# A change to a kernel

A Trainium2 kernel in raw Bass. Each change is traced through the code before it is run; then its result is given, and at the end why.

## The inputs

From the reference program:

~~~python
kernel_name = 'mk_metaformer_d1_conv_nchw384_r2_755444'
~~~

The reference program's inputs, by name, type and shape:

~~~text
x: float32 [16, 192, 32, 32]
L0_conv_weight: float32 [192, 1, 7, 7]
L0_ffn_W1: float32 [768, 192]
L0_ffn_b1: float32 [768]
L0_ffn_W2: float32 [192, 768]
L0_ffn_b2: float32 [192]
~~~

## The kernel

This version passes the check below.

~~~python
import concourse.bass as bass
from concourse import mybir
from contextlib import ExitStack
F32 = mybir.dt.float32
F16 = mybir.dt.float16
ALU = mybir.AluOpType
ACT = mybir.ActivationFunctionType
AX = mybir.AxisListType
P = 128
B, C, H, W = 16, 192, 32, 32
PIX = H * W
HID = 4 * C
KS, PAD = 7, 3
GROUPS = 5
C1 = C - P
HALF = PIX // 2
QTR = HALF // 2
RB = 4
NB = H // RB
NN = B * NB
PAIRS = B // 2
SG = 16
NSG = C // SG
BLK = NN * SG
CG = 4
NCG = C // CG
UW = 64
NQ = 3 * RB
WW = CG * NQ * W
KW = CG // 2 * KS * W
KP = 8
XSC = 16.0
QB, QEPS = 128.0, 1e-5
CLIP = 127.99999237060547
MT = HID // P
RP1 = HID // GROUPS // 3
RP2 = C // GROUPS
FT = (B // GROUPS * GROUPS) * 2
GT = FT // GROUPS
OW = HALF + QTR
WTN = (3 * HID + MT * C) // 2
PREP = 14
ARENA = 52480
YR, Y2R = 9, 8
YC = 3
KEPT = 4
LAGA = GT
LAGH = LAGA + 1
LAG2 = LAGH + 1
LAGE = LAG2 + 1
LAGF = LAGE + GT
VBLK = {k: (0, 1, 2, 3, 8, 9, 10) if k < PAIRS - 2 else tuple(range(9)) for k in range(PAIRS)}
BATCH = ((0, 2), (2, 6), (6, 10), (10, 15))
BSTEP = (-2, -1, 0, 1)
FREED = {3: 2, 4: 3, 5: 3, 6: 4, 7: 4, 8: 4}
PNORM = range(1, 8)
THIRD, FOURTH = 5, 26
BUFS = [(0, 1, 0, 1, 0, 2)[u] if u <= THIRD else (1, 0, 2)[u % 3] if u < FOURTH else (3, 2, 1, 0)[(u - FOURTH) % 4]
        for u in range(NCG)]
ROOM = {THIRD: 3, FOURTH: 23}
HA, HL, LP = 2, 4, 3
LAST = FT - LAGH
ORDER = {False: (*range(HA, MT), *range(HA)), True: (*range(LP, MT), *range(LP))}
def build(nc, x, cw, w1, b1, w2, b2, out):
    ctx = ExitStack()
    with ctx:
        arena = ctx.enter_context(nc.sbuf_tensor("arena", [P, ARENA], F32))
        def view(at, words, dt=F32):
            v = arena[:, at:at + words]
            return v if dt == F32 else v.bitcast(dt)
        def sb(name, shape, dt=F32):
            return ctx.enter_context(nc.sbuf_tensor(name, shape, dt))
        def sem(name):
            return ctx.enter_context(nc.semaphore(name))
        kz_d = nc.dram_tensor("kz_d", (NCG, W, CG * KS * W), F32).ap()
        park_d = nc.dram_tensor("park_d", (2 * (B - KEPT), P, RB * C), F32).ap()
        X1 = view(0, NN * C).rearrange("p (n c) -> p n c", n=NN)
        XB = NN * C
        XN = view(XB, C * NN).rearrange("p (c n) -> p c n", c=C)
        R = XB + C * NN
        PW = 3 * PIX
        nat = [view(at, PW).rearrange("p (s n) -> p s n", s=3) for at in (XB - 2 * NB * C, R)]
        KX = view(2 * 2 * NB * C, W * KW)[0:2 * NCG].rearrange("p (w s a u) -> p w s a u", w=W, s=CG // 2, a=KS)
        spare = XB + WW + WTN + GROUPS * (3 * C + HID)
        wb_at = [R, R + WW, XB, spare]
        assert WW <= NN * CG * ROOM[THIRD] and spare + WW <= XB + NN * CG * ROOM[FOURTH]
        WF = [view(at, WW) for at in wb_at]
        WB = [w.rearrange("p (c d m) -> p d c m", d=3, c=CG) for w in WF]
        at = XB + WW
        WT = view(at, WTN)
        W1A, W1M, W1Q = [WT[:, i * HID // 2:(i + 1) * HID // 2].bitcast(F16) for i in range(3)]
        W2T = WT[:, 3 * HID // 2:WTN].bitcast(F16).rearrange("p (m c) -> p m c", m=MT)
        at += WTN
        w1w = view(at, GROUPS * 3 * C).rearrange("p (g n) -> p g n", g=GROUPS)
        at += GROUPS * 3 * C
        w2w = view(at, GROUPS * HID).rearrange("p (g n) -> p g n", g=GROUPS)
        assert at + GROUPS * HID <= XB + 6 * BLK
        w1s = [w1w[:, g, 0:3 * C // 2].bitcast(F16).rearrange("p (r c) -> p r c", r=3) for g in range(GROUPS)]
        w2s = [w2w[:, g, 0:HID // 2].bitcast(F16).rearrange("p (m f) -> p m f", m=MT) for g in range(GROUPS)]
        TT = view(XB, 2 * 3 * HALF // 2, F16).rearrange("p (r k n) -> p r k n", r=2, k=3)
        assert 3 * HALF <= WW
        at = XB + WW + WTN
        TN = view(at, 2 * RB * C).rearrange("p (r j c) -> p r j c", r=2, j=RB)
        at += 2 * RB * C
        Y2 = view(at, Y2R * OW).rearrange("p (r n) -> p r n", r=Y2R)
        ST2 = view(at, 5 * NB * 6).rearrange("p (n k) -> p n k", n=5 * NB)
        DF2 = view(at + 5 * NB * 6, 5 * NB)
        at += Y2R * OW
        XL = [view(at + i * C * RB, C * RB).rearrange("p (n c) -> p n c", n=RB) for i in range(3)]
        at += 3 * C * RB
        XF = [view(at + i * C * RB, C * RB).rearrange("p (n c) -> p n c", n=RB) for i in range(2)]
        at += 2 * C * RB
        HI = view(at, MT * HALF, F16).rearrange("p (r m n) -> p r m n", r=2, m=MT)
        SA = view(at, NN * 6).rearrange("p (n k) -> p n k", n=NN)
        assert at + NN * 6 <= XB + 8 * BLK and at >= XB + 4 * BLK
        at += MT * HALF
        YB = at
        at = ARENA - P - P // 2
        assert YB + YC * MT * HALF <= at and R + PW <= at and R + 2 * WW <= at
        ones, ident = view(at, P), view(at + P, P // 2, F16)
        KK = 2 * KS * KS
        kraw, kacc = [view(7 * 2 * NB * C - (2 - k) * KK, KK)[0:2 * NCG].rearrange("p (s a b) -> p s a b", s=CG // 2, a=KS)
                      for k in range(2)]
        identf = sb("identf", [P, P])
        b1s = sb("b1s", [P, MT])
        b2s = sb("b2s", [P, 2])
        eps = sb("eps", [P, 2])
        ST = sb("ST", [P, 2 * NB, 6])
        DF = sb("DF", [P, 2 * NB])
        SM = sb("SM", [P, NN])
        VR = sb("VR", [P, NN])
        wsum = sb("wsum", [P, 2 * GROUPS])
        wmean = sb("wmean", [P, 2 * GROUPS])
        am = sb("am", [P, GT])
        am2 = sb("am2", [P, GT])
        gm = sb("gm", [P, 10])
        gs = sb("gs", [P, 2])
        bank = [ctx.enter_context(nc.psum_tensor(f"bank{i}", [P, 512], F32)) for i in range(8)]
        cps = bank[0:4]
        t1a = bank[4][:, 0:480].bitcast(F16)
        t1b = bank[5][:, 0:480].bitcast(F16)
        t2 = [bank[2 + m // 3][:, (m % 3) * 96:(m % 3) * 96 + 95].bitcast(F16).rearrange("p (g q) -> p g q", g=GROUPS)
              for m in range(MT)]
        m1p = bank[0:2]
        m2a, m2b = bank[2], bank[3]
        tA, tB = bank[4], bank[5]
        xA, xB = bank[6], bank[7]
        row = xB[0:1, QTR:QTR + P]
        top = [xB[:, QTR + P + k:QTR + P + k + 1] for k in range(2)]
        consts = sem("consts"); zeroed = sem("zeroed"); ld_k = sem("ld_k"); ker_step = sem("ker_step")
        st_ker = [sem(f"st_ker{i}") for i in range(W // KP)]
        ld_x = [sem(f"ld_x{i}") for i in range(2)]
        tr1 = sem("tr1"); ev_x = sem("ev_x")
        bn = sem("bn"); mom = sem("mom"); bnA = sem("bnA"); mixA = sem("mixA"); mix = sem("mix"); vsum = sem("vsum"); var = sem("var")
        sd = sem("sd"); rs = sem("rs"); nm = sem("nm")
        xnA = sem("xnA"); xnV = sem("xnV"); blank = sem("blank")
        ld_wb = [sem(f"ld_wb{i}") for i in range(4)]
        conv = sem("conv"); cev = sem("cev")
        ld_w = sem("ld_w"); ld_b = sem("ld_b"); bias_step = sem("bias_step")
        prep_sum = sem("prep_sum"); prep_tot = sem("prep_tot"); prep_mean = sem("prep_mean")
        prep_sign = sem("prep_sign"); prep_t = sem("prep_t"); prep_done = sem("prep_done")
        st_pk = [sem(f"st_pk{k}") for k in range(PAIRS)]; ld_l = [sem(f"ld_l{i}") for i in range(3)]; ld_f = [sem(f"ld_f{i}") for i in range(2)]
        tnv = sem("tnv"); trP = sem("trP"); trQ = sem("trQ"); thi = sem("thi"); tlo = sem("tlo")
        mm1 = sem("mm1"); ev1 = sem("ev1"); amx = sem("amx")
        gmx = sem("gmx"); gall = sem("gall"); gsc_t = sem("gsc_t"); gsc = sem("gsc")
        gelu = sem("gelu"); hiA = sem("hiA"); hiV = sem("hiV"); lo2 = sem("lo2"); lo2v = sem("lo2v")
        mm2 = [sem("mm2a"), sem("mm2b")]; ev2 = sem("ev2"); amx2 = sem("amx2")
        gmx2 = sem("gmx2"); gtr = [sem(f"gtr{i}") for i in range(2)]; gone = [sem(f"gone{i}") for i in range(2)]; gall2 = sem("gall2"); gsc2_t = sem("gsc2_t"); gsc2 = sem("gsc2")
        xps = sem("xps"); xpl = sem("xpl"); ld_g = [sem(f"ld_g{i}") for i in range(GT - 1)]; fin = sem("fin"); f15 = sem("f15")
        st_o = [sem(f"st_o{i}") for i in range(Y2R)]; st_f15 = sem("st_f15")
        block = ctx.enter_context(nc.Block())
        def x1half(h, parked):
            return X1[:, RB * h:RB * h + RB, :] if parked is None or h < 2 * KEPT else parked
        def yslot(u):
            r = u % YR
            at = YB + r * MT * HALF if r < YC else KEPT * NB * C + (r - YC) * MT * HALF
            return view(at, MT * HALF).rearrange("p (g n) -> p g n", n=QTR)
        def low_half(u, m0, m1):
            y = yslot(u)[:, 2 * m0:2 * m1, :].bitcast(F16)
            return y.rearrange("p g (n e) -> p g n e", e=2)[:, :, :, 0]
        def hib(u, m0, m1):
            return HI[:, u % 2, m0:m1, :].rearrange("p m (h n) -> p (m h) n", n=QTR)
        def ha(u):
            return HL if u >= LAST else HA
        def lows(u):
            return 2 * (u + 1) if u < LAST else 2 * LAST + u + 1 - LAST
        early = list(range(FT - GT + 1, FT))
        at = XB + WW + WTN
        XE = [*XL, *(view(at + i * RB * C, RB * C).rearrange("p (n c) -> p n c", n=RB) for i in range(2))]
        turned = {v: pair for v, pair in zip(early, ((bank[0], bank[1]), (tA, tB), (m2a, m2b), (xA, xB), (bank[0], bank[1])))}
        def turn(u):
            return turned.get(u, (xA, xB))
        def conv_out_parts(g):
            return X1[:, :, g * CG:(g + 1) * CG], cps[g % 4][:, :].rearrange("p (c n) -> p n c", c=CG)
        def uses(u):
            return BUFS[:u + 1].count(BUFS[u])
        def user_before(u):
            return max((k for k in range(u) if BUFS[k] == BUFS[u]), default=-1)
        def mean1(k):
            return SM[:, 2 * NB * (k % 3):2 * NB * (k % 3 + 1)]
        def var1(k):
            return VR[:, 2 * NB * (k % 3):2 * NB * (k % 3 + 1)]
        KER_STEPS = 8 + W + 1
        def unit_pieces(k):
            return [i for i in range(W // KP) if i * KP * KW < (k - 1) * 2 * NB * C and (i + 1) * KP * KW > (k - 2) * 2 * NB * C]
        def batch_of(i):
            return next(k for k, (a, z) in enumerate(BATCH) if a <= i < z)
        def taken(i):
            return batch_of(i) + 1
        def load_bands(q, u, rows):
            q.wait_ge(blank, 1 if u < THIRD else 2 if u < FOURTH else 3)
            if user_before(u) >= 0:
                q.wait_ge(conv, user_before(u) + 1)
            for r in rows:
                dst = WF[BUFS[u]][r * W:(r + 1) * W].rearrange("p (c q) -> p c q", c=CG)
                q.dma_start(dst[:, :, (r + 1) * W:(r + 1 + KS) * W], kz_d[u].rearrange("w (c q) -> w c q", c=CG)) \
                    .then_inc(ld_wb[BUFS[u]], 16)
        def store_upper(q, u, slot, done):
            for e in range(2):
                at = u % 2 * HALF + e * QTR
                q.dma_start(out[u // 2, P:C, at:at + QTR], Y2[e * C1:(e + 1) * C1, slot, HALF:OW]).then_inc(done, 16)
        @block.sync
        def _(sp):
            for h in range(2):
                sp.dma_start(kraw[h * NCG:(h + 1) * NCG], cw.rearrange("(g h s) o a b -> h g (s o) a b", h=2, s=CG // 2)[h]) \
                    .then_inc(ld_k, 16)
            def load_x(k):
                t = nat[k % 2]
                sp.dma_start(t[:, 0:2, :], x[2 * k:2 * k + 2, 0:P, :].rearrange("b c n -> c b n")).then_inc(ld_x[k % 2], 16)
                for e in range(2):
                    sp.dma_start(t[e * C1:(e + 1) * C1, 2, :], x[2 * k + e, P:C, :]).then_inc(ld_x[k % 2], 16)
            load_x(0)
            load_x(1)
            for k in range(2, PAIRS):
                i = k - 2
                if i < W // KP:
                    sp.wait_ge(ker_step, 8 + KP * (i + 1))
                    for h in range(2):
                        sp.dma_start(kz_d[:, KP * i:KP * (i + 1), h * KW:(h + 1) * KW],
                                     KX[h * NCG:(h + 1) * NCG, KP * i:KP * (i + 1)].rearrange("p w s a u -> p w (s a u)")) \
                            .then_inc(st_ker[i], 16)
                sp.wait_ge(tr1, NB * (k - 1))
                load_x(k)
            for done in st_ker:
                sp.wait_ge(done, 32)
            for u in range(NCG):
                load_bands(sp, u, range(RB) if u < 2 else range(RB // 2))
            sp.wait_ge(cev, NCG)
            for k in range(KEPT // 2, PAIRS):
                a = 4 * (k - KEPT // 2)
                sp.dma_start(park_d[a:a + 4].rearrange("h p m -> p h m"), X1[:, 2 * NB * k:2 * NB * (k + 1), :]
                             .rearrange("p (h n) c -> p h (n c)", h=4)).then_inc(st_pk[k], 16)
            def bring_on(h):
                sp.dma_start(XL[h % 3].rearrange("p n c -> p (n c)"), park_d[h - 2 * KEPT]).then_inc(ld_l[h % 3], 16)
            def bring_back(h):
                sp.dma_start(XF[h % 2].rearrange("p n c -> p (n c)"), park_d[h - 2 * KEPT]).then_inc(ld_f[h % 2], 16)
            def store(u, slot, done):
                b, half = u // 2, u % 2
                sp.dma_start(out[b, 0:P, half * HALF:(half + 1) * HALF], Y2[:, slot, 0:HALF]).then_inc(done, 16)
                if u not in early:
                    store_upper(sp, u, slot, done)
            for h in range(2):
                sp.wait_ge(f15, 2 * (h + 1))
                store(FT + h, Y2R - 2 + h, st_f15)
            sp.wait_ge(st_pk[KEPT // 2], 16)
            for h in range(2 * KEPT, 2 * KEPT + 3):
                bring_on(h)
            bring_back(2 * KEPT)
            bring_back(2 * KEPT + 1)
            for k in range(KEPT // 2 + 1, PAIRS):
                sp.wait_ge(st_pk[k], 16)
            for s in range(FT + LAGF + 2):
                h = s + 1
                if 2 * KEPT + 3 <= h < FT:
                    sp.wait_ge(tnv, h - 2)
                    bring_on(h)
                u = s - LAGF - 1
                if 0 <= u < FT:
                    sp.wait_ge(fin, u + 1)
                    store(u, u % Y2R, st_o[u % Y2R])
                    if 2 * KEPT <= u < early[0] - 2:
                        bring_back(u + 2)
                if s == FT:
                    sp.wait_ge(tnv, FT)
                    for i, h in enumerate(early):
                        if i == 3:
                            sp.wait_ge(trQ, FT)
                        sp.dma_start(XE[i].rearrange("p n c -> p (n c)"), park_d[h - 2 * KEPT]).then_inc(ld_g[i], 16)
            for r in range(Y2R):
                sp.wait_ge(st_o[r], 48 * len(range(r, FT, Y2R)))
            sp.wait_ge(st_f15, 96)
        @block.gpsimd
        def _(pool):
            def diagonal(m):
                pool.affine_select(out=m, in_=m, compare_op=ALU.not_equal, fill=1.0, base=0,
                                   pattern=[[-1, P]], channel_multiplier=1).then_inc(consts, 1)
            pool.memset(identf[:, :], 0.0).then_inc(consts, 1)
            pool.wait_ge(consts, 1)
            diagonal(identf[:, :])
            pool.memset(eps[:, 0:1], 1e-6).then_inc(consts, 1)
            pool.memset(eps[:, 1:2], 1e-5 / (XSC * XSC)).then_inc(consts, 1)
            pool.memset(KX[:, W // 2:], 0.0).then_inc(zeroed, 1)
            pool.memset(ident, 0.0).then_inc(consts, 1)
            pool.wait_ge(consts, 5)
            diagonal(ident)
            pool.memset(ones, 1.0).then_inc(consts, 1)
            pool.wait_ge(tr1, NB * PAIRS)
            for i in range(6):
                last = pool.memset(view(R + i * WW // 3, WW // 3), 0.0)
            last.then_inc(blank, 1)
            pool.wait_ge(conv, ROOM[THIRD])
            pool.memset(WF[2], 0.0).then_inc(blank, 1)
            pool.wait_ge(conv, ROOM[FOURTH])
            pool.memset(WF[3], 0.0).then_inc(blank, 1)
            pool.wait_ge(conv, ROOM[FOURTH] + 1)
            for q in range(GROUPS):
                pool.dma_start(w1w[0:RP1, q, :], w1[q * 3 * RP1:(q + 1) * 3 * RP1, :]
                               .rearrange("(p r) c -> p (r c)", r=3)).then_inc(ld_w, 16)
                pool.dma_start(w2w[0:RP2, q, :], w2[q * RP2:(q + 1) * RP2, :]).then_inc(ld_w, 16)
            for m in (W1A, W1M, W1Q):
                pool.memset(m[:, GROUPS * 3 * RP1:], 0.0).then_inc(prep_done, 1)
            pool.memset(W2T[:, :, GROUPS * RP2:], 0.0).then_inc(prep_done, 1)
            def normal(h):
                pool.wait_ge(nm, PAIRS + taken(h // 2))
                if h == PNORM[0]:
                    pool.wait_ge(tnv, h)
                if h >= 2:
                    pool.wait_ge(trQ, h - 1)
                for jj in range(RB):
                    n = RB * h + jj
                    last = pool.tensor_scalar(TN[:, h % 2, jj, :], X1[:, n, :], VR[:, n:n + 1], SM[:, n:n + 1], ALU.mult, ALU.add)
                last.then_inc(tnv, 1)
            for h in PNORM:
                normal(h)
            def low(u, m0, m1):
                for m in range(m0, m1):
                    last = pool.tensor_tensor(out=low_half(u, m, m + 1), in0=yslot(u)[:, 2 * m:2 * m + 2, :],
                                              in1=hib(u, m, m + 1), op=ALU.subtract)
                last.then_inc(lo2, 1)
            for u in range(LAST):
                pool.wait_ge(hiV, u + 1)
                low(u, HA, MT)
                pool.wait_ge(hiA, u + 1)
                low(u, 0, HA)
            for u in range(LAST, FT):
                pool.wait_ge(hiA, u + 1)
                low(u, 0, LP)
        @block.scalar
        def _(act):
            act.dma_start(b1s[:, :], b1.rearrange("(m p) -> p m", p=P), allow_slow_non_contiguous=True).then_inc(ld_b, 16)
            act.dma_start(b2s[:, 0:1], b2[0:P].rearrange("(p o) -> p o", o=1)).then_inc(ld_b, 16)
            for e in range(2):
                act.dma_start(b2s[e * C1:(e + 1) * C1, 1:2], b2[P:C].rearrange("(p o) -> p o", o=1)).then_inc(ld_b, 16)
            act.wait_ge(consts, 4)
            def bring(k):
                for j in range(NB):
                    t = NB * k + j
                    act.wait_ge(tr1, t + 1)
                    if j == 0:
                        for i in unit_pieces(k):
                            act.wait_ge(st_ker[i], 32)
                    if t == NB * 6:
                        act.wait_ge(ker_step, KER_STEPS)
                    if t == NB * (PAIRS - 1):
                        act.wait_ge(tr1, NB * (PAIRS - 1))
                    n = 2 * NB * k + j
                    act.activation(X1[:, n:n + NB + 1:NB, :], bank[t % 8][:, 0:2 * C].rearrange("p (b c) -> p b c", b=2),
                                   ACT.Copy).then_inc(ev_x, 1)
            def deviation(k):
                act.wait_ge(var, k + 1)
                v = var1(k)
                act.activation(v, v, ACT.Sqrt, bias=eps[:, 0:1], scale=1.0 / C).then_inc(sd, 1)
            def normal1(k):
                act.wait_ge(nm, k + 1)
                for n in range(2 * NB):
                    if n not in VBLK[k]:
                        b = 2 * NB * k + n
                        last = act.activation(XN[:, :, b], X1[:, b, :], ACT.Identity, bias=mean1(k)[:, n:n + 1],
                                              scale=var1(k)[:, n:n + 1])
                last.then_inc(xnA, 1)
            for k in range(PAIRS + 1):
                if k == PAIRS - 1:
                    bring(k)
                if k:
                    deviation(k - 1)
                if k < PAIRS - 1:
                    bring(k)
                if k:
                    normal1(k - 1)
            def sign(dst, src, mean):
                act.activation(dst, src, ACT.Sign, bias=mean, scale=1.0).then_inc(prep_sign, 1)
            def signs(i):
                if i < GROUPS:
                    sign(w1s[i][0:RP1], w1w[0:RP1, i, :].rearrange("p (r c) -> p r c", r=3), wmean[0:RP1, i:i + 1])
                else:
                    q = i - GROUPS
                    sign(w2s[q][0:RP2], w2w[0:RP2, q, :].rearrange("p (m f) -> p m f", m=MT),
                         wmean[0:RP2, GROUPS + q:GROUPS + q + 1])
            for done in st_ker:
                act.wait_ge(done, 32)
            for g in range(2, NCG):
                load_bands(act, g, range(RB // 2, RB))
                if g >= 38:
                    act.wait_ge(prep_mean, 2)
                    signs(g - 38)
            n = GROUPS * 3 * RP1
            act.wait_ge(prep_t, 1)
            for dst, src, ch in ((W1A, t1a, slice(0, P)), (W1Q, t1b, slice(0, P)), (W1M, t1a, slice(0, C1)),
                                 (W1M, t1b, slice(C1, P))):
                o = dst[ch, 0:n].rearrange("p (g q r) -> p g r q", g=GROUPS, r=3)
                i = src[ch, :].rearrange("p (g r q) -> p g r q", g=GROUPS, r=3)[:, :, :, 0:RP1]
                act.activation(o, i, ACT.Copy).then_inc(prep_done, 1)
            def second_weights():
                act.wait_ge(prep_t, 2)
                for m in range(MT):
                    act.activation(W2T[:, m, 0:GROUPS * RP2].rearrange("p (g q) -> p g q", g=GROUPS), t2[m], ACT.Copy) \
                        .then_inc(prep_done, 1)
            def x_alone(h):
                act.wait_ge(xps, h + 1)
                act.activation(Y2[:, Y2R - 2 + h, 0:HALF], xA[:, :], ACT.Copy).then_inc(f15, 1)
                act.activation(Y2[:, Y2R - 2 + h, HALF:OW], xB[:, 0:QTR], ACT.Copy).then_inc(f15, 1)
            def deviation2(k):
                a, z = BATCH[k]
                cols = slice(a * NB, z * NB)
                act.wait_ge(var, PAIRS + k + 1)
                act.activation(VR[:, cols], VR[:, cols], ACT.Sqrt, bias=eps[:, 1:2],
                               scale=1.0 / (C * XSC * XSC)).then_inc(sd, 1)
            def token_high(h):
                if h >= 2:
                    act.wait_ge(mm1, MT * (h - 1))
                act.wait_ge(trP, h + 1)
                act.activation(TT[:, h % 2, 0, :], tA[:, :], ACT.Copy).then_inc(thi, 1)
                act.wait_ge(trQ, h + 1)
                act.activation(TT[:, h % 2, 1, :], tB[:, :], ACT.Copy).then_inc(thi, 1)
            def hidden(s, m):
                c = s * MT + m
                act.wait_ge(mm1, c + 1)
                if m == 0:
                    if s >= YR:
                        act.wait_ge(mm2[1], s - YR + 1)
                    elif s >= YC:
                        act.wait_ge(st_pk[KEPT // 2 + s - YC], 16)
                        act.wait_ge(f15, 4)
                        act.wait_ge(var, PAIRS + FREED[s])
                act.activation(yslot(s)[:, 2 * m:2 * m + 2, :], m1p[c % 2][:, :].rearrange("p (h n) -> p h n", h=2),
                               ACT.Identity, bias=b1s[:, m:m + 1], scale=1.0).then_inc(ev1, 1)
            def gelus(u, part):
                act.wait_ge(gsc, u // GT + 1)
                y = yslot(u)[:, 4 * part:4 * part + 4, :]
                act.activation(y, y, ACT.Gelu, scale=gm[:, 5:6]).then_inc(gelu, 1)
            def high(u, m0, m1):
                act.wait_ge(gelu, 3 * (u + 1))
                if u >= 2:
                    act.wait_ge(mm2[1], u - 1)
                last = act.activation(hib(u, m0, m1), yslot(u)[:, 2 * m0:2 * m1, :], ACT.Copy)
                if m1 == ha(u):
                    last.then_inc(hiA, 1)
            def result(u, part):
                if part == 0:
                    if u >= Y2R:
                        act.wait_ge(st_o[u % Y2R], 48 * (u // Y2R))
                    elif u >= Y2R - 2:
                        act.wait_ge(st_f15, 48 * (u - Y2R + 3))
                    act.wait_ge(mm2[0], u + 1)
                    act.activation(Y2[:, u % Y2R, 0:HALF], m2a[:, :], ACT.Identity, bias=b2s[:, 0:1], scale=1.0).then_inc(ev2, 1)
                else:
                    act.wait_ge(mm2[1], u + 1)
                    act.activation(Y2[:, u % Y2R, HALF:OW], m2b[:, 0:QTR], ACT.Identity, bias=b2s[:, 1:2], scale=1.0) \
                        .then_inc(ev2, 1)
            for s in range(-2, FT + LAGF):
                if s == -2:
                    second_weights()
                    deviation2(0)
                    x_alone(0)
                    x_alone(1)
                u, k, w, first = s - LAGA, s - LAGH, s - LAGE, s % GT == 0
                if s > FT and 0 <= w < FT:
                    result(w, 0)
                for m in range(MT):
                    if 0 <= s < FT:
                        hidden(s, m)
                    if m < 2 and 0 <= k < FT and 2 * m < ha(k):
                        high(k, 2 * m, 2 * m + 2)
                    if m == 0 and 0 <= w < FT:
                        result(w, 1)
                    if m == MT - 1 and 0 <= s - LAG2 and s < FT:
                        result(s - LAG2, 0)
                    if m == 2 and 0 <= s + 1 < FT:
                        token_high(s + 1)
                    if m >= 3 and 0 <= u < FT and not first:
                        gelus(u, m - 3)
                    for b in range(1, len(BATCH)):
                        if BSTEP[b] + 1 == s and m == 3:
                            deviation2(b)
                if 0 <= u < FT and first:
                    for part in range(3):
                        gelus(u, part)
            for u in early:
                act.wait_ge(fin, u + 1)
                store_upper(act, u, u % Y2R, st_o[u % Y2R])
        @block.vector
        def _(dve):
            v = nc.vector
            dve.wait_ge(ld_k, 32)
            rev = slice(None, None, -1)
            def rot(s, k):
                w = kraw[:, s, :, :]
                if k == 1:
                    return w[:, :, rev].rearrange("p a b -> p b a")
                if k == 2:
                    return w[:, rev, rev]
                return w[:, rev, :].rearrange("p a b -> p b a")
            n = 0
            for k in (1, 2, 3):
                for s in range(2):
                    v.tensor_tensor(out=kacc[:, s, :, :], in0=(kraw if k == 1 else kacc)[:, s, :, :], in1=rot(s, k),
                                    op=ALU.add).then_inc(ker_step, 1)
                n += 2
                dve.wait_ge(ker_step, n)
            v.tensor_scalar(kacc, kacc, 0.25, None, ALU.mult).then_inc(ker_step, 1)
            v.memset(KX[:, 0:W // 2], 0.0).then_inc(ker_step, 1)
            dve.wait_ge(ker_step, 8)
            for w in range(W):
                if w == W // 2:
                    dve.wait_ge(zeroed, 1)
                u0, u1 = max(0, w - PAD), min(W, w + PAD + 1)
                cols = kacc[:, :, rev, w + PAD + 1 - u1:w + PAD + 1 - u0]
                v.tensor_copy(KX[:, w, :, :, u0:u1], cols[:, :, :, rev]).then_inc(ker_step, 1)
            v.memset(wsum[:, :], 0.0).then_inc(ker_step, 1)
            MIX = 9
            def have(kk):
                k = max(0, kk - PAIRS)
                return min(kk, PAIRS) * 2 * NB + sum(q - p for p, q in BATCH[:k]) * NB
            def merge(kk, st, df, sm, vr):
                dve.wait_ge(bn, have(kk + 1))
                v.tensor_tensor(out=df, in0=st[:, :, 1], in1=st[:, :, 4], op=ALU.subtract).then_inc(mom, 1)
                v.tensor_tensor(out=sm, in0=st[:, :, 1], in1=st[:, :, 4], op=ALU.add).then_inc(mom, 1)
                v.tensor_tensor(out=vr, in0=st[:, :, 2], in1=st[:, :, 5], op=ALU.add).then_inc(mom, 1)
                dve.wait_ge(mom, 4 * kk + 3)
                v.tensor_tensor(out=df, in0=df, in1=df, op=ALU.mult).then_inc(mom, 1)
                dve.wait_ge(mom, 4 * kk + 4)
                v.scalar_tensor_tensor(out=vr, in0=df, scalar=float(C // 4), in1=vr, op0=ALU.mult, op1=ALU.add).then_inc(vsum, 1)
                v.tensor_scalar(sm, sm, -0.5, None, ALU.mult).then_inc(var, 1)
            def stats1(k):
                if k >= 3:
                    dve.wait_ge(xnA, k - 2)
                    dve.wait_ge(xnV, k - 2)
                for j in range(NB):
                    if k == PAIRS - 1 and j == NB // 2:
                        factors1(k - 1)
                    dve.wait_ge(ev_x, NB * k + j + 1)
                    for n in (j, j + NB):
                        v.bn_stats(ST[:, n, :], X1[:, 2 * NB * k + n, :]).then_inc(bn, 1)
                merge(k, ST[:, 0:2 * NB, :], DF[:, 0:2 * NB], mean1(k), var1(k))
            def factors1(k):
                mul, add = var1(k), mean1(k)
                dve.wait_ge(sd, k + 1)
                v.reciprocal(mul, mul).then_inc(rs, 1)
                dve.wait_ge(rs, k + 1)
                v.tensor_tensor(out=add, in0=add, in1=mul, op=ALU.mult).then_inc(nm, 1)
            def normal1(k):
                mul, add = var1(k), mean1(k)
                dve.wait_ge(nm, k + 1)
                for n in VBLK[k]:
                    b = 2 * NB * k + n
                    last = v.tensor_scalar(XN[:, :, b], X1[:, b, :], mul[:, n:n + 1], add[:, n:n + 1], ALU.mult, ALU.add)
                last.then_inc(xnV, 1)
            for k in range(PAIRS + 1):
                if 0 < k < PAIRS - 1:
                    factors1(k - 1)
                    normal1(k - 1)
                if k < PAIRS:
                    stats1(k)
                if k == PAIRS - 1:
                    normal1(k - 1)
                if k == PAIRS:
                    factors1(k - 1)
                    normal1(k - 1)
            def weight_sums(q):
                dve.wait_ge(ld_w, 32 * GROUPS)
                v.reduce_sum(wsum[0:RP1, q:q + 1], w1w[0:RP1, q, :], axis=AX.X).then_inc(prep_sum, 1)
                v.reduce_sum(wsum[0:RP2, GROUPS + q:GROUPS + q + 1], w2w[0:RP2, q, :], axis=AX.X).then_inc(prep_sum, 1)
            def weight_means():
                dve.wait_ge(prep_tot, 1)
                v.tensor_scalar(wmean[:, 0:GROUPS], bank[4][:, 0:GROUPS], -1.0 / (3 * RP1 * C), None, ALU.mult) \
                    .then_inc(prep_mean, 1)
                v.tensor_scalar(wmean[:, GROUPS:], bank[4][:, GROUPS:2 * GROUPS], -1.0 / (RP2 * HID), None, ALU.mult) \
                    .then_inc(prep_mean, 1)
                dve.wait_ge(ld_b, 64)
                v.tensor_scalar(b1s[:, :], b1s[:, :], XSC, None, ALU.mult).then_inc(bias_step, 1)
            def lower_statistics(a, z):
                for n in range(a, z):
                    v.bn_stats(SA[:, n, :], X1[:, n, 0:P]).then_inc(bnA, 1)
            def lower_whole():
                dve.wait_ge(bnA, NN)
                v.tensor_tensor(out=SA[:, :, 0], in0=SA[:, :, 1], in1=SA[:, :, 4], op=ALU.add).then_inc(mixA, 1)
                v.tensor_tensor(out=SA[:, :, 3], in0=SA[:, :, 1], in1=SA[:, :, 4], op=ALU.subtract).then_inc(mixA, 1)
                v.tensor_tensor(out=SA[:, :, 2], in0=SA[:, :, 2], in1=SA[:, :, 5], op=ALU.add).then_inc(mixA, 1)
                dve.wait_ge(mixA, 2)
                v.tensor_tensor(out=SA[:, :, 3], in0=SA[:, :, 3], in1=SA[:, :, 3], op=ALU.mult).then_inc(mixA, 1)
                dve.wait_ge(mixA, 4)
                v.scalar_tensor_tensor(out=SA[:, :, 2], in0=SA[:, :, 3], scalar=float(P // 4), in1=SA[:, :, 2], op0=ALU.mult,
                                       op1=ALU.add).then_inc(mixA, 1)
            PARTS = 14
            for g in range(NCG):
                dve.wait_ge(conv, g + 1)
                dst, src = conv_out_parts(g)
                v.tensor_tensor(out=dst, in0=src, in1=dst, op=ALU.add).then_inc(cev, 1)
                if g == 32:
                    dve.wait_ge(cev, P // CG)
                if 32 <= g < 32 + PARTS:
                    lower_statistics((g - 32) * NN // PARTS, (g - 31) * NN // PARTS)
                if 28 <= g < 28 + GROUPS:
                    weight_sums(g - 28)
                if g == 35:
                    weight_means()
                if g == 32 + PARTS:
                    lower_whole()
            def statistics(k):
                a, z = BATCH[k]
                for n in range(a * NB, z * NB):
                    v.bn_stats(ST2[:, n - a * NB, :], X1[:, n, P:C]).then_inc(bn, 1)
                n0, n1, m = a * NB, z * NB, (z - a) * NB
                sa, sb_, sm, vr, df = SA[:, n0:n1, :], ST2[:, 0:m, :], SM[:, n0:n1], VR[:, n0:n1], DF2[:, 0:m]
                at = MIX * k
                if k == 0:
                    dve.wait_ge(mixA, 5)
                dve.wait_ge(bn, have(PAIRS + k + 1))
                v.tensor_tensor(out=sb_[:, :, 0], in0=sb_[:, :, 1], in1=sb_[:, :, 4], op=ALU.add).then_inc(mix, 1)
                v.tensor_tensor(out=sb_[:, :, 3], in0=sb_[:, :, 1], in1=sb_[:, :, 4], op=ALU.subtract).then_inc(mix, 1)
                v.tensor_tensor(out=df, in0=sb_[:, :, 2], in1=sb_[:, :, 5], op=ALU.add).then_inc(mix, 1)
                dve.wait_ge(mix, at + 2)
                v.tensor_tensor(out=sb_[:, :, 3], in0=sb_[:, :, 3], in1=sb_[:, :, 3], op=ALU.mult).then_inc(mix, 1)
                v.tensor_tensor(out=sa[:, :, 1], in0=sa[:, :, 0], in1=sb_[:, :, 0], op=ALU.subtract).then_inc(mix, 1)
                v.scalar_tensor_tensor(out=sm, in0=sa[:, :, 0], scalar=2.0, in1=sb_[:, :, 0], op0=ALU.mult,
                                       op1=ALU.add).then_inc(mix, 1)
                dve.wait_ge(mix, at + 4)
                v.scalar_tensor_tensor(out=df, in0=sb_[:, :, 3], scalar=float(C1 // 4), in1=df, op0=ALU.mult,
                                       op1=ALU.add).then_inc(mix, 1)
                dve.wait_ge(mix, at + 5)
                v.tensor_tensor(out=sa[:, :, 1], in0=sa[:, :, 1], in1=sa[:, :, 1], op=ALU.mult).then_inc(mix, 1)
                dve.wait_ge(mix, at + 7)
                v.tensor_tensor(out=vr, in0=sa[:, :, 2], in1=df, op=ALU.add).then_inc(mix, 1)
                dve.wait_ge(mix, at + 9)
                v.scalar_tensor_tensor(out=vr, in0=sa[:, :, 1], scalar=P * C1 / (4 * C), in1=vr, op0=ALU.mult,
                                       op1=ALU.add).then_inc(var, 1)
            def scales(k):
                a, z = BATCH[k]
                cols = slice(a * NB, z * NB)
                dve.wait_ge(sd, PAIRS + k + 1)
                v.reciprocal(VR[:, cols], VR[:, cols]).then_inc(rs, 1)
                dve.wait_ge(rs, PAIRS + k + 1)
                v.scalar_tensor_tensor(out=SM[:, cols], in0=SM[:, cols], scalar=-1.0 / 6.0, in1=VR[:, cols], op0=ALU.mult,
                                       op1=ALU.mult).then_inc(nm, 1)
            def normal(h):
                i, half = h // 2, h % 2
                dve.wait_ge(nm, PAIRS + taken(i))
                if i >= KEPT:
                    dve.wait_ge(ld_l[h % 3], 16 * ((h - 2 * KEPT) // 3 + 1))
                if h >= 2:
                    dve.wait_ge(trQ, h - 1)
                if h and h - 1 in PNORM:
                    dve.wait_ge(tnv, h)
                x1 = x1half(h, XL[h % 3])
                for jj in range(RB):
                    n = RB * h + jj
                    last = v.tensor_scalar(TN[:, h % 2, jj, :], x1[:, jj, :], VR[:, n:n + 1], SM[:, n:n + 1], ALU.mult, ALU.add)
                last.then_inc(tnv, 1)
            def token_low(h):
                t = TT[:, h % 2, :, :]
                dve.wait_ge(thi, 2 * h + 2)
                v.tensor_tensor(out=t[:, 2, :], in0=tB[:, :], in1=t[:, 1, :], op=ALU.subtract).then_inc(tlo, 1)
                dve.wait_ge(tlo, 2 * h + 1)
                v.tensor_tensor(out=t[0:C1, 1, :], in0=tA[0:C1, :], in1=t[0:C1, 0, :], op=ALU.subtract).then_inc(tlo, 1)
            def high(u):
                dve.wait_ge(gelu, 3 * (u + 1))
                if u >= 2:
                    dve.wait_ge(mm2[1], u - 1)
                v.tensor_copy(hib(u, ha(u), MT), yslot(u)[:, 2 * ha(u):2 * MT, :]).then_inc(hiV, 1)
                if u >= LAST:
                    dve.wait_ge(hiV, u + 1)
                    low(u, HL, MT)
                    dve.wait_ge(hiA, u + 1)
                    low(u, LP, HL)
            def low(u, m0, m1):
                v.tensor_tensor(out=low_half(u, m0, m1), in0=yslot(u)[:, 2 * m0:2 * m1, :], in1=hib(u, m0, m1),
                                op=ALU.subtract).then_inc(lo2v, 1)
            def largest(u):
                dve.wait_ge(ev1, MT * (u + 1))
                v.tensor_reduce(am[:, u % GT:u % GT + 1], yslot(u), AX.XY, ALU.max, apply_absolute_value=True).then_inc(amx, 1)
                if u % GT == GT - 1:
                    dve.wait_ge(amx, u + 1)
                    v.tensor_reduce(gm[:, 0:1], am[:, :], AX.X, ALU.max).then_inc(gmx, 1)
            def over_row(k, g):
                dve.wait_ge(gtr[k], g)
                v.tensor_reduce(gs[0:1, k:k + 1], row, AX.X, ALU.max).then_inc(gone[k], 1)
            def scale(g):
                dve.wait_ge(gall, g)
                v.tensor_scalar(gm[:, 2:3], top[0], 1.0 / XSC, QEPS, ALU.mult, ALU.add).then_inc(gsc_t, 1)
                v.reciprocal(gm[:, 3:4], top[0]).then_inc(gsc_t, 1)
                dve.wait_ge(gsc_t, 4 * g - 2)
                v.reciprocal(gm[:, 2:3], gm[:, 2:3]).then_inc(gsc_t, 1)
                dve.wait_ge(gsc_t, 4 * g - 1)
                v.tensor_scalar(gm[:, 4:5], gm[:, 2:3], QB / XSC, None, ALU.mult).then_inc(gsc_t, 1)
                dve.wait_ge(gsc_t, 4 * g)
                if g >= 2:
                    dve.wait_ge(gelu, 3 * GT * (g - 1))
                v.tensor_scalar(gm[:, 5:6], gm[:, 3:4], CLIP, gm[:, 4:5], ALU.mult, ALU.min).then_inc(gsc, 1)
            def largest2(u):
                dve.wait_ge(ev2, 2 * (u + 1))
                v.tensor_reduce(am2[:, u % GT:u % GT + 1], Y2[:, u % Y2R, :], AX.X, ALU.max,
                                apply_absolute_value=True).then_inc(amx2, 1)
                if u % GT == GT - 1:
                    dve.wait_ge(amx2, u + 1)
                    v.tensor_reduce(gm[:, 6:7], am2[:, :], AX.X, ALU.max).then_inc(gmx2, 1)
            def scale2(g):
                dve.wait_ge(gall2, g)
                v.tensor_scalar(gm[:, 8:9], top[1], QEPS, None, ALU.add).then_inc(gsc2_t, 1)
                v.reciprocal(gm[:, 7:8], top[1]).then_inc(gsc2_t, 1)
                dve.wait_ge(gsc2_t, 4 * g - 3)
                v.reciprocal(gm[:, 8:9], gm[:, 8:9]).then_inc(gsc2_t, 1)
                dve.wait_ge(gsc2_t, 4 * g - 1)
                v.tensor_scalar(gm[:, 8:9], gm[:, 8:9], QB, None, ALU.mult).then_inc(gsc2_t, 1)
                dve.wait_ge(gsc2_t, 4 * g)
                v.tensor_scalar(gm[:, 9:10], gm[:, 7:8], CLIP, gm[:, 8:9], ALU.mult, ALU.min).then_inc(gsc2, 1)
                dve.wait_ge(gsc2, g)
            def final(u):
                y = Y2[:, u % Y2R, :]
                if u in early:
                    dve.wait_ge(xpl, early.index(u) + 1)
                else:
                    dve.wait_ge(xps, 2 + u + 1)
                ta, tb = turn(u)
                v.scalar_tensor_tensor(out=y[:, 0:HALF], in0=y[:, 0:HALF], scalar=gm[:, 9:10], in1=ta[:, :], op0=ALU.mult, op1=ALU.add)
                v.scalar_tensor_tensor(out=y[:, HALF:OW], in0=y[:, HALF:OW], scalar=gm[:, 9:10], in1=tb[:, 0:QTR],
                                       op0=ALU.mult, op1=ALU.add).then_inc(fin, 1)
            dve.wait_ge(cev, NCG)
            for s in range(-2, FT + LAGF):
                for k in range(1, len(BATCH)):
                    if BSTEP[k] + 2 == s:
                        scales(k)
                g, g2 = s // GT, (s - LAGF) // GT + 1
                first, first2 = s % GT == 0 and 1 <= g <= FT // GT, (s - LAGF) % GT == 0 and 0 <= s - LAGF < FT
                if first:
                    if 0 <= s - LAGH < FT:
                        high(s - LAGH)
                    largest(s - 1)
                    if 0 <= s - LAGF < FT:
                        final(s - LAGF)
                    over_row(0, g)
                if s > 5 and s + 2 < FT:
                    normal(s + 2)
                if not first and 0 <= s - LAGH < FT:
                    high(s - LAGH)
                if first2:
                    over_row(1, g2)
                elif not first and 0 <= s - LAGF < FT:
                    final(s - LAGF)
                if first:
                    scale(g)
                elif 1 <= s <= FT:
                    largest(s - 1)
                if first2:
                    scale2(g2)
                    final(s - LAGF)
                if 0 <= s + 1 < FT:
                    token_low(s + 1)
                for k in range(len(BATCH)):
                    if BSTEP[k] == s:
                        statistics(k)
                if s == -2:
                    scales(0)
                    normal(0)
                if 0 <= s - LAGE < FT:
                    largest2(s - LAGE)
        @block.tensor
        def _(pe):
            t = nc.tensor
            pe.wait_ge(consts, 2)
            for k in range(PAIRS):
                pe.wait_ge(ld_x[k % 2], 48 * (k // 2 + 1))
                for j in range(NB):
                    n = NB * k + j
                    if n >= 8:
                        pe.wait_ge(ev_x, n - 7)
                    o = bank[n % 8][:, 0:2 * C].rearrange("p (b c) -> p b c", b=2)
                    cols = slice(j * P, (j + 1) * P)
                    for b in range(2):
                        t.transpose(o[:, b, 0:P], nat[k % 2][:, b, cols], identf[:, :])
                    t.transpose(o[:, :, P:C], nat[k % 2][:, 2, cols], identf[:, :]).then_inc(tr1, 1)
            pe.wait_ge(xnA, PAIRS)
            pe.wait_ge(xnV, PAIRS)
            pe.wait_ge(ev_x, NB * PAIRS)
            pe.wait_ge(consts, 7)
            def conv_group(g):
                if g >= 4:
                    pe.wait_ge(cev, g - 3)
                pe.wait_ge(ld_wb[BUFS[g]], 16 * RB * uses(g))
                dst = cps[g % 4]
                for c in range(CG):
                    ps = dst[:, c * NN:(c + 1) * NN].rearrange("p (i b) -> p i b", b=NB)
                    xn = XN[:, g * CG + c, :].rearrange("p (i b) -> p i b", b=NB)
                    for db in (0, 1, -1):
                        lo, hi = max(0, -db), min(NB, NB - db)
                        last = t.matmul(ps[:, :, lo:hi], WB[BUFS[g]][:, 1 - db, c, :], xn[:, :, lo + db:hi + db],
                                        start=(db == 0), stop=(db == -1))
                last.then_inc(conv, 1)
            for g in range(NCG):
                conv_group(g)
                if g == 33:
                    pe.wait_ge(prep_sum, 2 * GROUPS)
                    t.matmul(bank[4][:, 0:2 * GROUPS], ones, wsum[:, :], start=True, stop=True).then_inc(prep_tot, 1)
                if g == 43:
                    pe.wait_ge(prep_sign, GROUPS)
                    pe.wait_ge(prep_mean, 2)
                    for q in range(GROUPS):
                        for r in range(3):
                            c = (3 * q + r) * 64
                            t.transpose(t1a[:, c:c + RP1], w1s[q][0:RP1, r, 0:P], ident[0:RP1, 0:RP1])
                            last = t.transpose(t1b[:, c:c + RP1], w1s[q][0:RP1, r, C1:C], ident[0:RP1, 0:RP1])
                    last.then_inc(prep_t, 1)
            def x_back(h, parked, done=xps):
                x1 = x1half(h, parked)
                ta, tb = turn(h)
                for jj in range(RB):
                    t.transpose(ta[:, jj * P:(jj + 1) * P], x1[:, jj, 0:P], identf[:, :])
                for jj in range(2):
                    t.transpose(tb[:, jj * P:(jj + 1) * P], x1[:, 2 + jj, C1:C], identf[:, :])
                for jj in range(2):
                    last = t.transpose(tb[0:C1, jj * P:(jj + 1) * P], x1[:, jj, P:C], identf[:, :])
                last.then_inc(done, 1)
            def tokens(h):
                pe.wait_ge(tnv, h + 1)
                if h >= 1:
                    pe.wait_ge(tlo, 2 * h)
                for jj in range(RB):
                    last = t.transpose(tA[:, jj * P:(jj + 1) * P], TN[:, h % 2, jj, 0:P], identf[:, :])
                last.then_inc(trP, 1)
                for jj in range(RB):
                    last = t.transpose(tB[:, jj * P:(jj + 1) * P], TN[:, h % 2, jj, C1:C], identf[:, :])
                last.then_inc(trQ, 1)
            def hidden(s, m):
                c = s * MT + m
                if m == 0:
                    pe.wait_ge(tlo, 2 * s + 2)
                if c >= 2:
                    pe.wait_ge(ev1, c - 1)
                o = m1p[c % 2][:, :]
                fs = slice(m * P, (m + 1) * P)
                t.matmul(o, W1A[:, fs], TT[:, s % 2, 0, :], start=True, stop=False)
                t.matmul(o, W1M[:, fs], TT[:, s % 2, 1, :], start=False, stop=False)
                t.matmul(o, W1Q[:, fs], TT[:, s % 2, 2, :], start=False, stop=True).then_inc(mm1, 1)
            def as_row(k, largest, g):
                pe.wait_ge(largest, g)
                t.transpose(row, gm[:, 6 * k:6 * k + 1], identf[:, :]).then_inc(gtr[k], 1)
            def to_all(k, done, g):
                pe.wait_ge(gone[k], g)
                t.matmul(top[k], ones[0:1, :], gs[0:1, k:k + 1], start=True, stop=True).then_inc(done, 1)
            def products(u, m):
                return hib(u, m, m + 1), low_half(u, m, m + 1)
            def lower(u, i):
                order = ORDER[u >= LAST]
                m = order[i]
                if i == 0:
                    if u < LAST:
                        pe.wait_ge(lo2, lows(u) - 1)
                    if u >= 1:
                        pe.wait_ge(ev2, 2 * u - 1)
                if u >= LAST and m >= LP:
                    pe.wait_ge(lo2v, 2 * (u - LAST) + (1 if m >= HL else 2))
                if m == 0:
                    pe.wait_ge(lo2, lows(u))
                o = m2a[:, :].rearrange("p (h n) -> p h n", h=2)
                for n, src in enumerate(products(u, m)):
                    last = t.matmul(o, W2T[:, m, 0:P], src, start=(i == n == 0), stop=(i == MT - 1 and n == 1))
                if i == MT - 1:
                    last.then_inc(mm2[0], 1)
            def upper(u):
                if u >= 1:
                    pe.wait_ge(ev2, 2 * u)
                for m in range(MT):
                    for n, src in enumerate(products(u, m)):
                        for e in range(2):
                            last = t.matmul(m2b[e * C1:(e + 1) * C1, 0:QTR], W2T[:, m, P:C], src[:, e, :],
                                            start=(m == n == 0), stop=(m == MT - 1 and n == 1))
                last.then_inc(mm2[1], 1)
            pe.wait_ge(cev, NCG)
            for s in range(-2, FT + LAGF):
                if s == -2:
                    pe.wait_ge(prep_sign, 2 * GROUPS)
                    for m in range(MT):
                        for q in range(GROUPS):
                            last = t.transpose(t2[m][:, q, :], w2s[q][0:RP2, m, :], ident[0:RP2, 0:RP2])
                    last.then_inc(prep_t, 1)
                    for half in range(2):
                        if half:
                            pe.wait_ge(f15, 2)
                        x_back(FT + half, None)
                    continue
                v, u = s + 1 - LAGF, s - LAG2
                if s == -1:
                    tokens(0)
                if s == 0:
                    pe.wait_ge(prep_done, PREP)
                    pe.wait_ge(bias_step, 1)
                g, g2 = s // GT, (s - LAGF) // GT + 1
                first, first2 = s % GT == 0 and 1 <= g <= FT // GT, (s - LAGF) % GT == 0 and 0 <= s - LAGF < FT
                for m in range(MT):
                    if 0 <= s < FT:
                        hidden(s, m)
                    if 0 <= u < FT:
                        lower(u, m)
                    if m == 1 and 0 <= s < FT - 1:
                        tokens(s + 1)
                    if first and m == 2:
                        pe.wait_ge(f15, 4)
                        if s >= LAGF:
                            pe.wait_ge(fin, min(FT, s - LAGF + 1))
                        as_row(0, gmx, g)
                    if first and m == 3:
                        to_all(0, gall, g)
                    if first2 and m == 0:
                        as_row(1, gmx2, g2)
                    if first2 and m == 1:
                        to_all(1, gall2, g2)
                    if m == 4 and 0 <= v < early[0]:
                        if first:
                            pe.wait_ge(gsc, g)
                        pe.wait_ge(f15, 4)
                        if v:
                            pe.wait_ge(fin, v)
                        if v >= 2 * KEPT:
                            pe.wait_ge(ld_f[v % 2], 16 * ((v - 2 * KEPT) // 2 + 1))
                        x_back(v, XF[v % 2])
                if 0 <= u < FT:
                    upper(u)
                if s == FT + 1:
                    pe.wait_ge(ev1, MT * FT)
                    pe.wait_ge(ld_g[0], 16)
                    x_back(early[0], XE[0], xpl)
                    pe.wait_ge(tlo, 2 * FT)
                    pe.wait_ge(ld_g[1], 16)
                    x_back(early[1], XE[1], xpl)
                if s == FT + LAGF - GT:
                    pe.wait_ge(ev2, 2 * FT)
                    pe.wait_ge(ld_g[2], 16)
                    x_back(early[2], XE[2], xpl)
            for i in (3, 4):
                pe.wait_ge(fin, early[i] - 3)
                pe.wait_ge(ld_g[i], 16)
                x_back(early[i], XE[i], xpl)
def kernel(x, L0_conv_weight, L0_ffn_W1, L0_ffn_b1, L0_ffn_W2, L0_ffn_b2):
    import numpy as np
    import concourse.bacc as bacc
    from concourse.bass_utils import run_bass_kernel_spmd
    nc = bacc.Bacc("TRN2", target_bir_lowering=False, num_devices=1)
    arrays, args = {}, []
    for name, a in (("x", np.asarray(x).reshape(B, C, PIX)), ("cw", L0_conv_weight), ("w1", L0_ffn_W1),
                    ("b1", L0_ffn_b1), ("w2", L0_ffn_W2), ("b2", L0_ffn_b2)):
        a = np.ascontiguousarray(a)
        arrays[name] = a
        args.append(nc.dram_tensor(name, a.shape, mybir.dt.from_np(a.dtype), kind="ExternalInput").ap())
    out = nc.dram_tensor("out", (B, C, PIX), F32, kind="ExternalOutput").ap()
    build(nc, *args, out)
    r = run_bass_kernel_spmd(nc, [arrays], core_ids=[0])
    return r.results[0]["out"].reshape(B, C, H, W)
~~~

## The check

Each version is built for the chip and then run in the instruction-level simulator with its race detector on. The run must end, and the outputs must be finite and agree with the reference within bounds. A version can fail by a data race, a semaphore race, a deadlock, NaN or inf, wrong values, a read of memory that it has not written, or a refusal by the build. The simulator fills memory that was never written with NaN and refuses most reads of bytes that still belong to an earlier tile.

## Change 1, to the kernel above

~~~diff
--- before.py
+++ after.py
@@ -216,9 +216,8 @@
                 q.dma_start(dst[:, :, (r + 1) * W:(r + 1 + KS) * W], kz_d[u].rearrange("w (c q) -> w c q", c=CG)) \
                     .then_inc(ld_wb[BUFS[u]], 16)
         def store_upper(q, u, slot, done):
-            for e in range(2):
-                at = u % 2 * HALF + e * QTR
-                q.dma_start(out[u // 2, P:C, at:at + QTR], Y2[e * C1:(e + 1) * C1, slot, HALF:OW]).then_inc(done, 16)
+            at = u % 2 * HALF
+            q.dma_start(out[u // 2, P:C, at:at + HALF].rearrange("c (e n) -> e c n", e=2), Y2[:, slot, HALF:OW]).then_inc(done, 16)
         @block.sync
         def _(sp):
             for h in range(2):
@@ -287,8 +286,8 @@
                             sp.wait_ge(trQ, FT)
                         sp.dma_start(XE[i].rearrange("p n c -> p (n c)"), park_d[h - 2 * KEPT]).then_inc(ld_g[i], 16)
             for r in range(Y2R):
-                sp.wait_ge(st_o[r], 48 * len(range(r, FT, Y2R)))
-            sp.wait_ge(st_f15, 96)
+                sp.wait_ge(st_o[r], 32 * len(range(r, FT, Y2R)))
+            sp.wait_ge(st_f15, 64)
         @block.gpsimd
         def _(pool):
             def diagonal(m):
@@ -458,9 +457,9 @@
             def result(u, part):
                 if part == 0:
                     if u >= Y2R:
-                        act.wait_ge(st_o[u % Y2R], 48 * (u // Y2R))
+                        act.wait_ge(st_o[u % Y2R], 32 * (u // Y2R))
                     elif u >= Y2R - 2:
-                        act.wait_ge(st_f15, 48 * (u - Y2R + 3))
+                        act.wait_ge(st_f15, 32 * (u - Y2R + 3))
                     act.wait_ge(mm2[0], u + 1)
                     act.activation(Y2[:, u % Y2R, 0:HALF], m2a[:, :], ACT.Identity, bias=b2s[:, 0:1], scale=1.0).then_inc(ev2, 1)
                 else:
~~~

### Trace

1. The diff, hunk by hunk.
 - `store_upper`: two DMAs of [64, 256] become one. The DRAM side is `out[u // 2, P:C, at:at + HALF].rearrange("c (e n) -> e c n", e=2)`, the SBUF side is `Y2[:, slot, HALF:OW]`, and there is one increment of 16 on `done`.
 - End of the sync stream: the final waits on `st_o[r]` go from 48 to 32 per use, and the one on `st_f15` from 96 to 64.
 - ScalarE `result`: the slot-reuse waits go from 48 to 32 per use, on `st_o` and `st_f15`.

2. Address map of the new store. C - P = 64, HALF = 512, QTR = 256, OW = 768. The DRAM view has shape [2, 64, 256] with steps 256, 1024 and 1. Element (e, c, n) is channel 128 + c, pixel at + 256e + n. The SBUF view has 128 partitions of 256 words, columns 512 to 767. Taken in order, partition p = 64e + c meets (e, c). The old code sent `Y2[e * C1:(e + 1) * C1, slot, HALF:OW]` to `at = u % 2 * HALF + e * QTR`, which is the same map. For u = 0, partition 64 goes to channel 128, pixel 256 in both. For u = 29, at = 512, partition 127 goes to channel 191, pixels 768 to 1023, the last of the 1024. Nothing leaves `out`, and the values go where they went.

3. Are the bytes written before the read? `Y2[:, slot, HALF:OW]` is filled on all 128 partitions by `result(u, 1)` from `m2b[:, 0:QTR]`, whose two halves come from the e loop in `upper`. `final` then rewrites the whole range and raises `fin`. The sync stream has `sp.wait_ge(fin, u + 1)` before `store`, and the ScalarE tail has `act.wait_ge(fin, u + 1)`. For the two lone halves, `x_alone` writes HALF:OW and raises `f15` twice, and the store waits `2 * (h + 1)`. The merged read covers the union of the two old reads, so the same waits cover it.

4. Counts on `st_o`. FT = 30, GT = 6, Y2R = 8, so `early` is 25 to 29. For u = 0 the sync queue posts 16 for the lower channels and 16 for the upper, 32 together. For u = 8, `result` waits `32 * (8 // 8)` = 32 on `st_o[0]`, which only u = 0 has fed; u = 8 cannot store before its own result. For u = 16 the wait is 64 after u = 0 and 8, exact. For u = 29, slot 5, the wait is 96 after u = 5, 13 and 21. Early units post 16 from sync and 16 from the ScalarE queue. The final wait is 4 × 32 = 128 for r = 0 to 5 and 3 × 32 = 96 for r = 6 and 7. `len(range(6, 30, 8))` is 3, which agrees. No wait asks for more than is posted.

5. Counts on `st_f15`. h = 0 posts 32 and h = 1 posts 32. u = 6 waits `32 * (6 - 8 + 3)` = 32 and u = 7 waits 64; the end waits 64. Can the wait of 32 be met by a mixture? Two stores share one semaphore, and the second may be in flight when the first finishes. The Trainium skill's DMA page states that completions on one queue are not FIFO and warns of precisely this sharing. Does the edit alter that exposure? Before, 48 was the first store's total among 96 and the two groups were issued by the same queue in the same order; now it is 32 among 64. Each group still consists of whole DMAs issued on sync, with the second behind `f15` at 4. The first threshold still equals the complete first group and the second the complete sum, so the relation the detector sees between groups is unchanged. The long path to u = 6, through mixed hidden and product work, also lies between.

6. A remaining old count? Users of `st_o` and `st_f15` are the two final waits and the two waits in `result`; `store` and the early tail only increment. All four were edited, so neither a hang nor an early pass comes from a missed multiple.

7. Is the new DMA's pair of operands legal? The sides have shapes [2, 64, 256] and [128, 256], both 32768 elements. Every other DMA in the kernel pairs equal shapes: `bring_on` folds `(n c)`, and the bias loads add `o=1`. If the builder demanded equal shapes it would refuse this line. The printed lines show no such check. The SBUF side keeps partitions in dim 0, so the DMA page's warning about non-leading dims stepping partitions is not triggered; the three-dimensional pattern is on DRAM. Rows of 256 words are contiguous on both sides, so 128 runs of 1 KiB are moved. Matching them needs only a split of 128 partitions into 2 × 64. The Trainium skill does not say whether shapes must match, so this point stays a risk, not a finding.

8. How many engines serve it? By the DMA page k divides the slowest dims, 2 and 128 if kept as written, giving 2 engines. On HWDGE the sequencer then posts the remaining 14 at once, and the total is still 16. With 128 runs over 2 engines the descriptors are about 64 each, far under 65,535. Every wait asks for complete multiples, so only speed is affected.

9. Forecast. Addresses, producers and all semaphore totals agree. The riskiest new access is the merged read of `Y2[:, slot, HALF:OW]`, closed by `sp.wait_ge(fin, u + 1)` and, for reuse, by `32 * (u // Y2R)`. The one open point is a build refusal over unequal operand shapes; next, distantly, the shared `st_f15`. A pass is somewhat more likely than a refusal.

Verdict before the run: it passes the check (chance of passing: 56 in 100).

### Result

The version failed with a semaphore race.

~~~text
SemaphoreRace: Activation (I-1616) waits for semaphore $199 st_f15 >= 32, which can be met by SP (I-301) (incremented it to 32) and also by SP (I-304) (incremented it to 64): on hardware the wait may pass after either.
~~~

## Trying a fix

I-1616 is ScalarE's slot-reuse wait in `result` for u = 6: `32 * (6 - 8 + 3)` = 32. SP's I-301 is the merged store of lone half 0 (16 + 16 = 32), I-304 that of half 1 (64). Both halves feed `st_f15`; `f15` orders their producers, not their completions. In the change, `rearrange("c (e n) -> e c n", e=2)` makes the slowest dims 2 and 128, so by the engine rule k = 2: 14 increments come at once from the sequencer, without waiting for data on the other engines. The separate 64-partition stores had k = 16, like the lower store, which likely let the old wait pass. Step 5 missed this. The counts are kept apart here: a semaphore per half, rather than an extra SP wait between them. `st_o` rounds are already separated by reuse waits.

~~~diff
--- before.py
+++ after.py
@@ -168,5 +168,5 @@
         gmx2 = sem("gmx2"); gtr = [sem(f"gtr{i}") for i in range(2)]; gone = [sem(f"gone{i}") for i in range(2)]; gall2 = sem("gall2"); gsc2_t = sem("gsc2_t"); gsc2 = sem("gsc2")
         xps = sem("xps"); xpl = sem("xpl"); ld_g = [sem(f"ld_g{i}") for i in range(GT - 1)]; fin = sem("fin"); f15 = sem("f15")
-        st_o = [sem(f"st_o{i}") for i in range(Y2R)]; st_f15 = sem("st_f15")
+        st_o = [sem(f"st_o{i}") for i in range(Y2R)]; st_f15 = [sem(f"st_f15{i}") for i in range(2)]
         block = ctx.enter_context(nc.Block())
         def x1half(h, parked):
@@ -261,5 +261,5 @@
             for h in range(2):
                 sp.wait_ge(f15, 2 * (h + 1))
-                store(FT + h, Y2R - 2 + h, st_f15)
+                store(FT + h, Y2R - 2 + h, st_f15[h])
             sp.wait_ge(st_pk[KEPT // 2], 16)
             for h in range(2 * KEPT, 2 * KEPT + 3):
@@ -288,5 +288,6 @@
             for r in range(Y2R):
                 sp.wait_ge(st_o[r], 32 * len(range(r, FT, Y2R)))
-            sp.wait_ge(st_f15, 64)
+            for done in st_f15:
+                sp.wait_ge(done, 32)
         @block.gpsimd
         def _(pool):
@@ -460,5 +461,5 @@
                         act.wait_ge(st_o[u % Y2R], 32 * (u // Y2R))
                     elif u >= Y2R - 2:
-                        act.wait_ge(st_f15, 32 * (u - Y2R + 3))
+                        act.wait_ge(st_f15[u - Y2R + 2], 32)
                     act.wait_ge(mm2[0], u + 1)
                     act.activation(Y2[:, u % Y2R, 0:HALF], m2a[:, :], ACT.Identity, bias=b2s[:, 0:1], scale=1.0).then_inc(ev2, 1)
~~~

Each half now posts exactly 32 on its own semaphore. Unit 6 waits on `st_f15[0]`, unit 7 on `st_f15[1]`, and SP waits for both at the end, so no uncounted increment exists on either. One semaphore more than before should fit. The `st_o` waits count complete rounds, and a slot is stored again only after its wait. A second fault hidden behind the two-engine store remains possible but looks unlikely. Chance of passing: 90 in 100.

The patched version passed the check.

The run confirms that a semaphore for each lone half satisfies the check; the patched version was not run on a chip. It is a cure: each wait of 32 now asks for everything its semaphore receives, so increments of the other half cannot help to meet it. The merged store and the overlap of the two halves' stores remain. The price is one more semaphore. That 16 engines for each store let the old wait pass stays likely, not proven.

## Why change 1 failed

The rule that decides the case is the DMA page of the Trainium skill: completions are not FIFO per issuing engine, and increments of two DMAs in flight on one semaphore mix. An increment that a wait did not count is safe when ordered after the wait or after the increments that it counted. For h = 1, `sp.wait_ge(f15, 2 * (h + 1))` orders ScalarE's copies, not the completion of the first half's stores.

Before the change all six stores ran on 16 engines each, and that likely let the old wait pass the check. The old 48 of 96 had the same form.

Met by such a mixture, the wait by itself does not keep `result(6, 0)` from overwriting columns 0:HALF of slot 6 while the h = 0 lower store still reads them. The printed code has another order that does: ScalarE gets there only after `hidden(14, m)`, whose tokens waited for loads on `ld_l`. Those loads run behind the store on the same 16 rings of the sync queue, and within one ring a later packet's write comes after an earlier packet's read. So the wait fails the check, but damaged data does not follow from it here.

The trace in hindsight. Step 5 met the fault and closed it wrongly. It cited the DMA page's warning, then argued that "the relation the detector sees between groups is unchanged" because 32 of 64 resembles 48 of 96. That rested on the passing code, and it left out that the merge changes how many engines carry each upper store. Its other support, that a "long path to u = 6" lies between, does not put the second half's increments after that wait or after the first half's: that wait is the first on `st_f15`, and the sync stream waits for it only at its very end.

Step 8 then worked out 2 engines and 14 increments posted at once, but concluded "Every wait asks for complete multiples, so only speed is affected". A multiple of 16 is no proof where several DMAs share the semaphore: 14 + 14 from the upper stores leaves 4 to reach 32.

Step 7's risk of a build refusal over shapes did not occur; the patched version keeps that merged DMA. Step 9 ranked the shared `st_f15` only distantly, behind that risk, and so had the order reversed. The counts on `st_o` in step 4 hold, since each slot's next store follows a wait for the full earlier sum.

To carry over. When a change reshapes DMAs that share a semaphore, recompute k for each, and check that every wait below the total in flight could be met only by the DMAs it is meant for. A partial sum in whole multiples of 16 does not show that.
